# A change to a kernel

A Trainium2 kernel in raw Bass. Each change is traced through the code before it is run; then its result is given, and at the end why.

## The inputs

From the reference program:

~~~python
kernel_name = 'mk_conv_seq_d2_conv_nchw64_r4_cb755f'
~~~

The reference program's inputs, by name, type and shape:

~~~text
x: float32 [32, 16, 56, 56]
L0_conv_beta: float32 [16]
L1_conv_w_off: float32 [27, 16, 3, 3]
L1_conv_b_off: float32 [27]
L1_conv_w: float32 [16, 16, 3, 3]
L1_conv_b: float32 [16]
L1_conv_gamma: float32 [16]
L1_conv_beta: float32 [16]
~~~

## The kernel

This version passes the check below. Parts that the changes do not touch are left out, as marked.

~~~python
import concourse.bass as bass
from concourse import mybir
from contextlib import ExitStack
B, C, H, W = 32, 16, 56, 56
O = 16
KK = 9
HW = H * W
M_ALL = B * HW
GROUPS = 4
GB = B // GROUPS
PADW = W + 2
PADHW = (H + 2) * PADW
PAIRS = B // 2
UNIT_ROWS = 4
UNITS = H // UNIT_ROWS
N_UNITS = PAIRS * UNITS
UPX = UNIT_ROWS * W
WIN = 8
N_WIN = 15
BASE_WIN = 7
BASE_SHIFT = 4
STAGE_ROWS = UNIT_ROWS + 2 + WIN - 1
TOP = 64
NEAR = 2 * WIN
XT_ROWS = TOP + H + TOP
# ... lines 26 to 34 stand in the diff
Y_KINDS = 2 * WIN
VIEWS = H + 2
VIEW_ROWS = VIEWS + WIN - 1
STEPS = VIEWS // 2
SPAN = 19
LEFT = 6
RIGHT = 32 - LEFT
COLUMNS = tuple((first - LEFT, max(0, first - LEFT), min(W, first + RIGHT)) for first in range(0, W, SPAN))
GROUP = 5
G_SLOTS = 20
BLOCK = 8
BLOCKS = H // BLOCK
def program(nc, dr):
    fp32, f32r, i32 = mybir.dt.float32, mybir.dt.float32r, mybir.dt.int32
    ALU, ACT, AX = mybir.AluOpType, mybir.ActivationFunctionType, mybir.AxisListType
    def dram(name, offset, dims):
        return bass.AP(tensor=dr[name].tensor, offset=offset, ap=dims)
    def sub(tile, part, parts, offset, dims):
        pitch = tile[:].ap[0][0]
        return bass.AP(tensor=tile[:].tensor, offset=part * pitch + offset, ap=[[pitch, parts]] + dims)
    def peel(eng, count, body):
        body(0, False)
        with eng.Fori(1, count - 1) as it:
            body(it, False)
        body(count - 1, True)
# ... lines 60 to 63 left out
    with outer:
        def tools(stack):
            def sb(name, cols, dt=fp32, parts=128):
                return stack.enter_context(nc.sbuf_tensor(name, [parts, cols], dt))
            def ps(name, banks=1):
                return stack.enter_context(nc.psum_tensor(name, [128, 512 * banks], fp32))
            def sem(name):
                return stack.enter_context(nc.semaphore(name))
            return sb, ps, sem
        sb, ps, sem = tools(outer)
# ... lines 74 to 78 left out
        zeros = sb("zeros", XT_ROWS * C)
        image_tiles = ExitStack()
        sb, ps, sem = tools(image_tiles)
        X = sb("X", GROUPS * HW)
        XH = sb("XH", GROUPS * PADHW)
        with ExitStack() as st:
            sb, ps, sem = tools(st)
            CH = 448
            IT = GROUPS * HW // CH // 2
# ... lines 88 to 92 left out
            pix = [sb(f"pix{i}", 512, parts=112) for i in range(2)]
# ... lines 94 to 109 left out
            def _(sp):
                for g in range(GROUPS):
                    sp.dma_start(X[:, g * HW:(g + 1) * HW],
                                 dram("x", g * 128 * HW, [[HW, 128], [1, HW]])).then_inc(x_loaded[g], 16)
            @block.gpsimd
            def _(pool):
                pool.memset(XH[:, :], 0.0).then_inc(zeroed, 1)
                pool.memset(zeros[:, :], 0.0).then_inc(zeroed, 1)
                pool.wait_ge(zeroed, 2)
            @block.scalar
            def _(act):
                for tile, name in LOADS:
                    n = tile[:].shape[1]
                    act.dma_start(tile[:, :], dram(name, 0, [[n, 128], [1, n]])).then_inc(consts_loaded, 16)
# ... lines 124 to 139 left out
            def _(dve):
# ... lines 141 to 145 left out
                for g in range(GROUPS):
                    dve.wait_ge(x_loaded[g], 16)
                    last = nc.vector.reduce_sum(xs4[:, g:g + 1], X[:, g * HW:(g + 1) * HW], axis=AX.X)
# ... lines 149 to 152 left out
                for g in range(GROUPS):
                    v = X[:, g * HW:(g + 1) * HW]
# ... lines 155 to 233 left out
        with ExitStack() as st:
# ... lines 235 to 237 left out
            IT = H // ROWS
            xst = [sb(f"xst{i}", CH + W) for i in range(2)]
            xts = [sb(f"xts{i}", GB * ROWS * C, parts=W) for i in range(2)]
# ... lines 241 to 248 left out
            def _(pe):
                pe.wait_ge(padded, 2)
                def lead(c, g, yb):
                    wait(pe, with_beta, c - 1)
                    nc.tensor.matmul(ps_w[g % 2][:, 0:CH], wm[:, :], sub(X, 0, 128, g * HW + yb * CH, [[1, CH]]),
# ... lines 254 to 302 left out
            def _(sp):
                for first in (TOP - NEAR, TOP + H):
                    sp.dma_start(dram("xt", first * C, [[XT_ROW, W], [W * XT_ROW, B], [1, NEAR * C]]),
                                 sub(zeros, 0, W, 0, [[0, B], [1, NEAR * C]])).then_inc(stored_pads, 16)
                for row in (0, H + 1):
                    sp.dma_start(dram("xh", row * PADW, [[PADHW, 128], [128 * PADHW, GROUPS], [1, PADW]]),
                                 sub(XH, 0, 128, row * PADW, [[PADHW, GROUPS], [1, PADW]])).then_inc(stored_xh, 16)
                def body(yb, last):
                    for g in range(GROUPS):
                        sp.wait_ge(sorted_, yb * GROUPS + g + 1)
                        sp.dma_start(dram("xt", g * GB * W * XT_ROW + (TOP + yb * ROWS) * C,
# ... lines 314 to 316 left out
                        sp.dma_start(dram("xh", g * 128 * PADHW + (yb * ROWS + 1) * PADW, [[PADHW, 128], [1, ROWS * PADW]]),
# ... lines 318 to 325 left out
        with ExitStack() as st:
# ... lines 327 to 329 left out
            HALF = H // 2
            NCH = HALF // ROWS
# ... lines 332 to 334 left out
            x3 = [sb(f"x3{i}", H * PADW) for i in range(2)]
            om = [sb(f"om{i}", HALF * W) for i in range(2)]
# ... lines 337 to 342 left out
            def _(sp):
                sp.dma_start(woff[:, :], dram("woff", 0, [[3 * 2 * 32, 128], [1, 3 * 2 * 32]])).then_inc(w_loaded, 16)
                sp.dma_start(boff[:, :], dram("boff", 0, [[1, 128], [1, 1]])).then_inc(w_loaded, 16)
                def body(it, last):
                    for b in range(2):
                        pair = 2 * it + b
                        wait(sp, convolved, (pair - 1) * NCH)
                        for dy in range(3):
                            sp.dma_start(sub(x3[b], dy * 2 * C, 2 * C, 0, [[1, H * PADW]]),
                                         dram("xh", pair * 2 * C * PADHW + dy * PADW,
                                              [[PADHW, 2 * C], [1, H * PADW]])).then_inc(x3_loaded[b], 16)
# ... lines 354 to 359 left out
            def _(pe):
                pe.wait_ge(w_loaded, 32)
                pe.wait_ge(x3_padded, 2)
                def body(it, last):
                    for b in range(2):
                        pair = 2 * it + b
                        pe.wait_ge(x3_loaded[b], 48 * (it + 1))
                        for ch in range(NCH):
                            n = pair * NCH + ch
                            wait(pe, biased, n - 1)
                            for kx in range(3):
                                for j in range(4):
                                    i, h = j // 2, j % 2
                                    m = nc.tensor.matmul(ps_o[ch % 2][32 * j:32 * j + 32, 0:CH],
                                                         woff[:, (2 * kx + i) * 32:(2 * kx + i + 1) * 32],
                                                         sub(x3[b], 0, 128, (h * HALF + ch * ROWS) * PADW + kx,
# ... lines 376 to 380 left out
            def _(act):
                act.wait_ge(w_loaded, 32)
                def body(it, last):
                    for b in range(2):
                        pair = 2 * it + b
                        wait(act, om_stored[b], 64 * it)
                        for ch in range(NCH):
                            n = pair * NCH + ch
                            act.wait_ge(convolved, n + 1)
                            nc.scalar.activation(om[b][:, ch * CH:(ch + 1) * CH], ps_o[ch % 2][:, 0:CH],
                                                 ACT.Identity, bias=boff[:, 0:1]).then_inc(biased, 1)
                        act.wait_ge(biased, (pair + 1) * NCH)
                        for j in range(4):
                            i, h = j // 2, j % 2
                            act.dma_start(dram("om", (pair * 2 + i) * OM_IMG + h * HALF * W, [[HW, 32], [1, HALF * W]]),
                                          sub(om[b], 32 * j, 32, 0, [[1, HALF * W]])).then_inc(om_stored[b], 16)
                peel(act, PAIRS // 2, body)
                for b in range(2):
                    act.wait_ge(om_stored[b], 64 * PAIRS // 2)
        with ExitStack() as st:
            sb, ps, sem = tools(st)
            RPC = DCH // W
            HALF = DCH // 2
            oy = [sb(f"oy{i}", DCH) for i in range(2)]
            ox = [sb(f"ox{i}", DCH) for i in range(2)]
            logit = [sb(f"logit{i}", DCH) for i in range(2)]
            mask = [sb(f"mask{i}", DCH) for i in range(2)]
# ... lines 408 to 415 stand in the diff
            px_stored = [sem(f"px_stored{i}") for i in range(2)]
# ... lines 417 to 422 stand in the diff
                return sub(tile, 0, 128, 0, [[W, 2], [2 * W, RPC // 2], [1, W]])
            def sorted_rows(tile, first=0):
                return sub(tile, 0, 128, first * DCH, [[HALF, 2], [W, RPC // 2], [1, W]])
            @block.sync
# ... lines 427 to 453 stand in the diff
                    wait(act, low, n - 1)
                    nc.scalar.activation(sorted_rows(mask[b]), by_parity(logit[b]), ACT.Sigmoid).then_inc(masked, 1)
                    for r in range(WIN):
                        a = nc.scalar.activation(sorted_rows(tent_y[b], r), by_parity(oy[b]), ACT.Abs, bias=shift[:, r:r + 1])
                    a.then_inc(distant, 1)
                def back(n):
                    b = n % 2
                    act.wait_ge(scaled, n + 1)
                    wait(act, stored[b], 32 * (n // 2))
                    nc.scalar.copy(kinds(parts[b], 0, WIN), kinds(tent_y[b], 0, WIN)).then_inc(high, 1)
                def store(n):
# ... lines 465 to 490 stand in the diff
                        r = nc.vector.tensor_reduce(sub(ranges[k], 0, 128, n * RPC, [[1, RPC]]),
                                                    sub(tile, 0, 128, 0, [[W, RPC], [1, W]]), axis=AX.X, op=op)
                    r.then_inc(ranged, 1)
                    dve.wait_ge(distant, n + 1)
                    nc.vector.tensor_scalar(tent_y[b][:, :], tent_y[b][:, :], 1.0, 1.0,
                                            ALU.min, ALU.subtract).then_inc(capped, 1)
                    dve.wait_ge(capped, n + 1)
                    dve.wait_ge(masked, n + 1)
                    nc.vector.tensor_tensor(kinds(tent_y[b], 0, WIN), kinds(tent_y[b], 0, WIN),
                                            sub(mask[b], 0, 128, 0, [[0, WIN], [1, DCH]]), ALU.mult).then_inc(scaled, 1)
                    dve.wait_ge(high, n + 1)
                    nc.vector.tensor_tensor(kinds(parts[b], WIN, WIN), kinds(tent_y[b], 0, WIN),
                                            kinds(parts[b], 0, WIN).bitcast(fp32), ALU.subtract).then_inc(low, 1)
        with ExitStack() as st:
            sb, ps, sem = tools(st)
            ROW = TAPS_PX
            IMAGE = VIEW_ROWS * C
            sel32 = sb("sel32", 128)
            sel = sb("sel", 128, f32r)
            conv_w = sb("conv_w", KK * 32)
            conv_b = sb("conv_b", 1)
            at = sb("at", 1)
            stage = sb("stage", len(COLUMNS) * IMAGE)
            rows = [sb(f"rows{b}", KK * GROUP * W, f32r) for b in range(2)]
            place = [sb(f"place{b}", KK * GROUP * W) for b in range(2)]
# ... lines 516 to 526 left out
            rows_loaded = [sem(f"rows_loaded{b}") for b in range(2)]
            place_loaded = [sem(f"place_loaded{b}") for b in range(2)]
# ... lines 529 to 533 left out
            BATCHES = tuple((first, min(GROUP, STEPS - first)) for first in range(0, STEPS, GROUP))
            block = st.enter_context(nc.Block())
            def columns(v):
                first = 2 if v >= H + 1 else 1 if v >= H else 0
                end = 1 if v == 0 else 2 if v == 1 else 3
                return first * 3 * W, end * 3 * W
            def both(p):
                return columns(2 * p)[0], columns(2 * p + 1)[1]
            def two(tile, pitch, v, offset=0):
                lo, hi = columns(v)
                return sub(tile, 0, 128, offset + lo, [[pitch, 2], [1, hi - lo]])
            def taps(tile, part, parts, p, lo, hi):
                return sub(tile[p // GROUP % 2], part, parts, lo // W * GROUP * W + p % GROUP * W,
                           [[GROUP * W, (hi - lo) // W], [1, W]])
            def slot(v):
                return v % G_SLOTS * 2 * ROW
            def ahead(it, p, last):
                if p < STEPS:
                    return it, p
                return None if last else (it + 1, p - STEPS)
            def block_of(it, p):
                if p == BLOCK // 2:
                    return None
                at = (it, (p - BLOCK // 2 - 1) // (BLOCK // 2)) if p > BLOCK // 2 else (it - 1, BLOCKS - 1)
                if isinstance(at[0], int) and at[0] < 0:
                    return None
                return at + ((p - BLOCK // 2 - 1) % (BLOCK // 2) if p > BLOCK // 2 else p,)
            @block.sync
            def _(sp):
                def load_rows(pair, n):
                    first, count = BATCHES[n]
# ... lines 565 to 582 stand in the diff
                        for j, (x0, lo, hi) in enumerate(COLUMNS):
                            sp.dma_start(sub(stage, 32 * g + lo - x0, hi - lo, j * IMAGE + first * C, [[1, count * C]]),
                                         dram("xt", ((pair * 2 + g % 2) * W + lo) * XT_ROW + (TOP - 5 + first) * C,
                                              [[XT_ROW, hi - lo], [1, count * C]])).then_inc(stage_loaded[c], 16)
                def store(pair, n, blk):
                    sp.wait_ge(res_ready, n + 1)
                    for j in range(4):
                        i, h = j // 2, j % 2
                        sp.dma_start(dram("conv", (pair * 2 + i) * O * HW + (blk * BLOCK + h * UNIT_ROWS) * W,
                                          [[HW, O], [1, UPX]]), res[32 * j:32 * j + O, :]).then_inc(res_stored, 16)
                sp.wait_ge(cleared, 3)
                load_rows(0, 0)
                for c in range(len(BANDS)):
                    load_stage(0, c)
                def body(it, last):
                    for p in range(STEPS):
                        if p % GROUP == 0:
                            n = p // GROUP + 1
                            if n < len(BATCHES) or not last:
                                wait(sp, even_spread, STEPS * it + p)
                                load_rows(it + n // len(BATCHES), n % len(BATCHES))
                        for c, (first, count) in enumerate(BANDS):
                            if p == (min(first + count, VIEWS) - 1) // 2 and not last:
                                sp.wait_ge(sampled, STEPS * it + p + 1)
                                load_stage(it + 1, c)
                        if done := block_of(it, p):
                            if done[2] == BLOCK // 2 - 1:
                                store(done[0], BLOCKS * done[0] + done[1], done[1])
                peel(sp, PAIRS, body)
                store(PAIRS - 1, BLOCKS * PAIRS - 1, BLOCKS - 1)
                sp.wait_ge(res_stored, 64 * BLOCKS * PAIRS)
            @block.gpsimd
            def _(pool):
                for tile in (stage[:, :], rows[0][:, :].bitcast(fp32), rows[1][:, :].bitcast(fp32)):
                    pool.memset(tile, 0.0).then_inc(cleared, 1)
            @block.tensor
            def _(pe):
                pe.wait_ge(cast, 1)
                pe.wait_ge(consts_loaded, 16 * len(LOADS))
# ... lines 622 to 628 stand in the diff
                    lo, hi = columns(2 * p)
                    for i in range(2):
                        m = nc.tensor.matmul(ps_even_y[:, i * 512 + lo:i * 512 + hi], sel[32 * i:32 * i + 32, :],
                                             taps(rows, 32 * i, 32, p, lo, hi), start=True, stop=True)
                    m.then_inc(even_spread, 1)
                def spread_odd(it, p, i):
                    n = STEPS * it + p
                    wait(pe, odd_kept, 2 * n + i)
                    lo, hi = columns(2 * p + 1)
                    g = 2 + i
                    nc.tensor.matmul(ps_odd_y[:, lo:hi], sel[32 * g:32 * g + 32, :], taps(rows, 32 * g, 32, p, lo, hi),
                                     start=True, stop=True).then_inc(odd_spread, 1)
                def sample(it, p):
                    n = STEPS * it + p
                    for c, (first, count) in enumerate(BANDS):
                        if p == max(0, (first - WIN + 1) // 2):
                            pe.wait_ge(stage_loaded[c], 16 * 4 * len(COLUMNS) * (it + 1))
                    pe.wait_ge(tent_ready, n + 1)
                    wait(pe, even_kept, n)
                    wait(pe, odd_weighted, n)
                    for j, (x0, x_lo, x_hi) in enumerate(COLUMNS):
                        first, count = SPAN * j, min(SPAN, W - SPAN * j)
                        for g in range(4):
                            i, v = g % 2, 2 * p + g // 2
                            lo, hi = columns(v)
                            dims = [[W, (hi - lo) // W], [1, count]]
                            m = nc.tensor.matmul(sub(ps_v[g // 2], 0, 128, i * 512 + lo + first, dims),
                                                 stage[32 * g:32 * g + 32, j * IMAGE + v * C:j * IMAGE + (v + WIN) * C],
                                                 sub(tent_x[p % 3], 32 * g, 32, lo + first, dims), start=True, stop=True)
                    m.then_inc(sampled, 1)
                def reduce(it, blk, t):
# ... lines 660 to 662 left out
                    for k in range(2 * t, KK if t == BLOCK // 2 - 1 else 2 * t + 2):
                        ky = k // 3
                        for piece in range(2):
                            for j in range(4):
                                i, h = j // 2, j % 2
                                v = BLOCK * blk + UNIT_ROWS * h + ky
                                whole = min(UNIT_ROWS, G_SLOTS - v % G_SLOTS)
                                first, count = ((0, whole), (whole, UNIT_ROWS - whole))[piece]
                                if count:
                                    m = nc.tensor.matmul(
                                        ps_r[32 * j:32 * j + 32, first * W:(first + count) * W],
                                        conv_w[:, k * 32:(k + 1) * 32],
                                        sub(G, 0, 128, slot(v + first) + i * ROW + k * W, [[2 * ROW, count], [1, W]]),
                                        start=(k == 0), stop=(k == KK - 1), skip_group_check=True)
                        if k == KK - 1:
# ... lines 678 to 684 left out
                        sample(it, p)
                        spread_even(it, p)
                        if to:
                            rows_ready(*to)
                            spread_odd(*to, 0)
                        if at := block_of(it, p):
                            if at[2] == 0:
                                pe.wait_ge(even_weighted, STEPS * at[0] + BLOCK // 2 * (at[1] + 1) + 1)
                            reduce(*at)
                        if to:
                            spread_odd(*to, 1)
                peel(pe, PAIRS, body)
                pe.wait_ge(even_weighted, STEPS * PAIRS)
                for t in range(BLOCK // 2):
                    reduce(PAIRS - 1, BLOCKS - 1, t)
            @block.scalar
            def _(act):
                for tile, name in LOADS:
                    n = tile[:].shape[1]
                    act.dma_start(tile[:, :], dram(name, 0, [[n, 128], [1, n]])).then_inc(consts_loaded, 16)
                act.wait_ge(consts_loaded, 16 * len(LOADS))
                nc.scalar.copy(sel[:, :], sel32[:, :]).then_inc(cast, 1)
                def distance(it, p):
# ... lines 708 to 714 stand in the diff
                                         taps(place, 0, 128, p, lo, hi), ACT.Abs, bias=at[:, 0:1]).then_inc(distant, 1)
                def keep_odd(it, p, i):
                    n = STEPS * it + p
                    act.wait_ge(odd_spread, 2 * n + i + 1)
                    if i == 0:
                        wait(act, odd_weighted, n - 1)
                    lo, hi = columns(2 * p + 1)
                    nc.scalar.copy(odd_y[p % 3][:, i * ROW + lo:i * ROW + hi], ps_odd_y[:, lo:hi]).then_inc(odd_kept, 1)
                def keep_even(it, p):
                    n = STEPS * it + p
                    act.wait_ge(sampled, n + 1)
                    wait(act, even_weighted, n - 1)
                    nc.scalar.copy(two(even_v[p % 3], ROW, 2 * p), two(ps_v[0], 512, 2 * p)).then_inc(even_kept, 1)
                def result(n):
                    act.wait_ge(reduced, n + 1)
                    wait(act, res_stored, 64 * n)
                    nc.scalar.activation(res[:, :], ps_r[:, 0:UPX], ACT.Identity, bias=conv_b[:, 0:1]).then_inc(res_ready, 1)
                distance(0, 0)
                keep_odd(0, 0, 0)
                distance(0, 1)
                keep_odd(0, 0, 1)
                def body(it, last):
                    for p in range(STEPS):
# ... lines 738 to 790 left out
        with ExitStack() as st:
# ... lines 792 to 796 left out
            ranges = sb("ranges", len(RANGES) * 2 * KK * H, parts=PAIRS)
            unit_range = sb("unit_range", len(RANGES) * UNITS, parts=PAIRS)
            wide = sb("wide", 2 * UNITS, parts=PAIRS)
            bounds = sb("bounds", 2 * N_WIN, parts=PAIRS)
            need = sb("need", 2 * PU, parts=PAIRS)
            flags = sb("flags", FLAGS + 2, parts=PAIRS)
            tables = sb("tables", 2 * TABLE, parts=1)
            needed, ordinal = (tables[0:1, k * TABLE:(k + 1) * TABLE] for k in range(2))
            all_flags = sb("all_flags", PAIRS * FLAGS, parts=1)
            turn_of = sb("turn_of", TABLE, i32, parts=1)
            any_unit = sb("any_unit", N_UNITS, i32, parts=1)
            any_pair = sb("any_pair", PAIRS, i32, parts=1)
            outside_at = sb("outside_at", N_WIN, i32, parts=1)
            outside_at32 = sb("outside_at32", N_WIN, parts=1)
            far_any = sb("far_any", 1, parts=1)
            any_far = sb("any_far", 1, i32, parts=1)
            xsel = sb("xsel", 5 * 128, parts=64)
            xwin_bias = sb("xwin_bias", N_WIN)
            xconv_w = sb("xconv_w", KK * 32)
            xstage = [sb(f"xstage{i}", STAGE_ROWS * C) for i in range(2)]
            xrows = sb("xrows", KK * UPX, parts=64)
# ... lines 818 to 821 left out
            before, added_to = sb("before", UPX // 2), sb("added_to", UPX // 2)
# ... lines 823 to 830 left out
            def windows(eng, work):
                eng.wait_ge(S["x_tables"], 5)
                with eng.Fori(0, PAIRS) as pair:
                    some = eng.value_load(any_pair[0:1, bass.ds(pair, 1)], min_val=0, max_val=1)
                    with eng.If(some > 0):
                        with eng.Fori(0, UNITS) as u:
                            some_u = eng.value_load(any_unit[0:1, bass.ds(pair * UNITS + u, 1)], min_val=0, max_val=1)
                            with eng.If(some_u > 0):
                                with eng.Fori(0, N_WIN) as win:
                                    turn = eng.value_load(turn_of[0:1, bass.ds((pair * UNITS + u) * N_WIN + win, 1)],
                                                          min_val=0, max_val=TABLE)
                                    with eng.If(turn > 0):
                                        work(turn, pair, u, win)
# ... lines 844 to 846 left out
            def conv_quarters(tile, pair, u):
                for j in range(4):
                    i, h = j // 2, j % 2
                    yield (dram("conv", (pair * 2 + i) * O * HW + u * UPX + h * (UPX // 2), [[HW, O], [1, UPX // 2]]),
                           sub(tile, 32 * j, O, 0, [[1, UPX // 2]]))
            @block.sync
            def _(sp):
                for k, name in enumerate(RANGES):
                    n = 2 * KK * H
                    sp.dma_start(sub(ranges, 0, PAIRS, k * n, [[1, n]]), dram(name, 0, [[n, PAIRS], [1, n]])).then_inc(S["x_ranges"], 16)
                sp.dma_start(bounds[:, :], dram("bounds", 0, [[2 * N_WIN, PAIRS], [1, 2 * N_WIN]])).then_inc(S["x_ranges"], 16)
                sp.wait_ge(S["x_step"], 15)
                sp.dma_start(dram("needed", 0, [[PU, PAIRS], [1, PU]]), need[:, PU:]).then_inc(S["x_need_stored"], 16)
                sp.dma_start(dram("needed", TABLE, [[FLAGS, PAIRS], [1, FLAGS]]), flags[:, 0:FLAGS]).then_inc(S["x_need_stored"], 16)
                sp.wait_ge(S["x_need_stored"], 32)
                sp.dma_start(all_flags[:, :], dram("needed", TABLE, [[PAIRS * FLAGS, 1], [1, PAIRS * FLAGS]])
                             ).then_inc(S["x_need_loaded"], 16)
                sp.dma_start(needed, dram("needed", 0, [[TABLE, 1], [1, TABLE]])).then_inc(S["x_need_loaded"], 16)
# ... lines 865 to 867 left out
                with sp.If(far > 0):
                    for a, z in ((0, TOP - NEAR), (TOP + H + NEAR, XT_ROWS)):
                        sp.dma_start(dram("xt", a * C, [[XT_ROW, W], [W * XT_ROW, B], [1, (z - a) * C]]),
                                     sub(zeros, 0, W, 0, [[0, B], [1, (z - a) * C]])).then_inc(S["x_pads"], 16)
                    sp.wait_ge(S["x_pads"], 32)
                sp.nop()
                def work(turn, pair, u, win):
                    for i in range(2):
                        sp.dma_start(sub(xstage[i], 64 * i, W, 0, [[1, STAGE_ROWS * C]]),
                                     dram("xt", (pair * 2 + i) * W * XT_ROW + (TOP - 1 - 60 + u * UNIT_ROWS + win * WIN) * C,
                                          [[XT_ROW, W], [1, STAGE_ROWS * C]])).then_inc(S["x_loaded"], 16)
                    for part, kind in ((0, 1), (2, 0), (32, 2)):
                        sp.dma_start(sub(xrows, part, 2, 0, [[UPX, KK], [1, UPX]]),
                                     dram("om", pair * 2 * OM_IMG + kind * KK * HW + u * UPX,
                                          [[OM_IMG, 2], [HW, KK], [1, UPX]])).then_inc(S["x_loaded"], 16)
                    for there, here in conv_quarters(before, pair, u):
                        sp.dma_start(here, there).then_inc(S["x_before"], 16)
                    sp.wait_ge(S["x_added"], turn)
                    sp.sem_inc(S["x_turn"], 1)
                    for there, here in conv_quarters(added_to, pair, u):
                        sp.dma_start(there, here).then_inc(S["x_stored"], 16)
# ... lines 889 to 896 left out
            def _(dve):
# ... lines 898 to 903 left out
                n = 2 * KK * H
                for k, op in enumerate((ALU.max, ALU.min, ALU.max, ALU.min)):
                    step(nc.vector.tensor_reduce(unit_range[:, k * UNITS:(k + 1) * UNITS],
                                                 sub(ranges, 0, PAIRS, k * n, [[UNIT_ROWS, UNITS], [H, 2 * KK], [1, UNIT_ROWS]]),
                                                 axis=AX.XY, op=op))
                for k, op, bound in ((0, ALU.is_gt, float(RIGHT - SPAN - 1)), (1, ALU.is_lt, float(1 - LEFT))):
# ... lines 910 to 921 left out
                for k, first in enumerate((0, BASE_WIN + 2)):
                    step(nc.vector.tensor_reduce(flags[:, FLAGS + k:FLAGS + k + 1],
                                                 sub(need, 0, PAIRS, PU + first, [[N_WIN, UNITS], [1, BASE_WIN - 1]]),
# ... lines 925 to 938 left out
                def work(turn, pair, u, win):
# ... lines 940 to 963 left out
            def _(act):
                for tile, name in ((xsel, "xsel"), (xwin_bias, "win_bias"), (xconv_w, "conv_w"), (outside, "outside"),
                                   (outside_at32, "outside_at")):
                    parts, n = tile[:].shape
                    act.dma_start(tile[:, :], dram(name, 0, [[n, parts], [1, n]])).then_inc(S["x_consts"], 16)
                act.wait_ge(S["x_cleared"], 5)
                act.dma_start(xrows[4:6, :], dram("xfixed", 0, [[KK * UPX, 2], [1, KK * UPX]])).then_inc(S["x_fixed"], 16)
                act.wait_ge(S["x_consts"], 80)
                def work(turn, pair, u, win):
# ... lines 973 to 982 left out
            def _(pe):
# ... lines 984 to 986 left out
                taps = lambda q: sub(xrows, 0, 64, q * W, [[UPX, KK], [1, W]])
                def work(turn, pair, u, win):
                    pe.wait_ge(S["x_loaded"], 80 * turn)
                    pe.wait_ge(S["x_masked"], turn)
                    for q in range(UNIT_ROWS):
# ... lines 992 to 1000 left out
                        for i in range(2):
                            for ky in range(3):
                                m = nc.tensor.matmul(xps_v[:, i * 512 + ky * 3 * W:i * 512 + (ky + 1) * 3 * W],
                                                     xstage[i][:, (q + ky) * C:(q + ky + WIN) * C],
                                                     xtent[:, ky * 3 * W:(ky + 1) * 3 * W], start=True, stop=True)
                        m.then_inc(Q["x_sampled"][q], 1)
                    pe.wait_ge(Q["x_weighted"][UNIT_ROWS - 1], turn)
                    for k in range(KK):
                        for j in range(4):
                            i, h = j // 2, j % 2
                            m = nc.tensor.matmul(xps_r[32 * j:32 * j + 32, 0:UPX // 2], xconv_w[:, k * 32:(k + 1) * 32],
                                                 sub(xG, 0, 128, (i * UNIT_ROWS + 2 * h) * ROW + k * W, [[ROW, 2], [1, W]]),
                                                 start=(k == 0), stop=(k == KK - 1))
                    m.then_inc(S["x_reduced"], 1)
                windows(pe, work)
        with ExitStack() as st:
            sb, ps, sem = tools(st)
            CH = 448
            NCH = GROUPS * HW // CH
            PER = HW // CH
# ... lines 1021 to 1023 left out
            X = sb("conv_out", GROUPS * HW)
            XH = sb("image", GROUPS * PADHW)
            y = [sb(f"y{i}", HW) for i in range(2)]
            ps_s = [ps("ps_mean"), ps("ps_var")]
            loaded = [sem(f"conv_loaded{g}") for g in range(GROUPS)]
# ... lines 1029 to 1034 left out
            def _(sp):
                for g in range(GROUPS):
                    sp.dma_start(X[:, g * HW:(g + 1) * HW],
                                 dram("conv", g * 128 * HW, [[HW, 128], [1, HW]])).then_inc(loaded[g], 16)
                for g in range(GROUPS):
                    sp.dma_start(XH[:, g * PADHW:(g + 1) * PADHW],
                                 dram("xh", g * 128 * PADHW, [[PADHW, 128], [1, PADHW]])).then_inc(image_loaded[g], 16)
                for g in range(GROUPS):
                    sp.wait_ge(added, g + 1)
                    sp.dma_start(dram("out", g * 128 * HW, [[HW, 128], [1, HW]]), y[g % 2][:, :]).then_inc(out_stored[g % 2], 16)
# ... lines 1045 to 1053 left out
            def _(act):
# ... lines 1055 to 1057 left out
                for g in range(GROUPS):
                    wait(act, out_stored[g % 2], 16 * (g // 2))
                    nc.scalar.activation(y[g % 2][:, :], X[:, g * HW:(g + 1) * HW], ACT.Relu, scale=t[:, 8:9],
                                         bias=t[:, 10:11]).then_inc(activated, 1)
            @block.vector
            def _(dve):
# ... lines 1064 to 1068 left out
                for c in range(NCH):
                    if c % PER == 0:
                        dve.wait_ge(loaded[c // PER], 16)
# ... lines 1072 to 1080 left out
                step(nc.vector.tensor_scalar(t[:, 3:4], ps_s[1][:, 0:1], 1.0 / GB, 1e-5, ALU.mult, ALU.add))
                dve.wait_ge(act_step, 1)
                step(nc.vector.reciprocal(t[:, 5:6], t[:, 4:5]))
                step(nc.vector.scalar_tensor_tensor(t[:, 6:7], t[:, 5:6], t[:, 3:4], t[:, 4:5],
                                                    ALU.mult, ALU.add))
                step(nc.vector.reciprocal(t[:, 7:8], t[:, 6:7]))
                step(nc.vector.tensor_scalar(t[:, 8:9], t[:, 7:8], 2.0, vecs[:, 1:2], ALU.mult, ALU.mult))
                step(nc.vector.tensor_tensor(t[:, 9:10], t[:, 0:1], t[:, 8:9], ALU.mult))
                step(nc.vector.tensor_tensor(t[:, 10:11], vecs[:, 2:3], t[:, 9:10], ALU.subtract))
                for g in range(GROUPS):
                    dve.wait_ge(image_loaded[g], 16)
                    dve.wait_ge(activated, g + 1)
                    nc.vector.tensor_tensor(y[g % 2][:, :].rearrange("p (r w) -> p r w", w=W),
                                            y[g % 2][:, :].rearrange("p (r w) -> p r w", w=W),
                                            sub(XH, 0, 128, g * PADHW + PADW + 1, [[PADW, H], [1, W]]),
                                            ALU.add).then_inc(added, 1)
def shape_constants():
    import numpy as np
    f = np.float32
    p = np.arange(128)
    img, ch = p // C, p % C
    eye = np.eye(128, dtype=f)
    out = {"ident": eye, "same_image": (img[:, None] == img[None]).astype(f),
           "same_channel": (ch[:, None] == ch[None]).astype(f), "eps_eye": (1e-5 * eye).astype(f),
# ... lines 1105 to 1112 stand in the diff
    at = (np.arange(KK) % 3 - 1)[:, None] + np.arange(W)[None]
    xsel = np.zeros((64, 5, 128), f)
    for i in range(2):
        xsel[i, 0, 64 * i:64 * i + 64] = 1.0
        xsel[2 + i, 1 + i, :] = 1.0
        xsel[32 + i, 3 + i, :] = 1.0
    xsel[4, 0, :] = 1.0
    xsel[5, 0, :] = -(m % 64)
    out["xsel"] = xsel.reshape(64, 5 * 128)
    xfixed = np.ones((2, KK, UNIT_ROWS, W), f)
    xfixed[0] = at[:, None, :]
    out["xfixed"] = xfixed.reshape(2, KK * UPX)
    out["win_bias"] = -(WIN * np.arange(N_WIN)[None, :] - 60 + (p // C)[:, None]).astype(f)
    start = np.minimum(np.arange(W) // SPAN, len(COLUMNS) - 1) * SPAN
    off = p[:, None] % 64 - start[None]
    outside = np.ones((128, 2, KK, W), f)
    outside[:, 0] = ((off < -LEFT) | (off >= RIGHT))[:, None]
    out["outside"] = outside.reshape(128, 2 * TAPS_PX)
    out["outside_at"] = np.where(np.arange(N_WIN) == BASE_WIN, 0, TAPS_PX).astype(f).reshape(1, N_WIN)
    big = 3e38
    j = np.arange(N_WIN)
    start = WIN * j - 60
    hi = np.where(j > BASE_WIN, start - 1, big).astype(f)
    lo = np.where(j < BASE_WIN, start + WIN, -big).astype(f)
    out["bounds"] = np.broadcast_to(np.stack([hi, lo])[None], (PAIRS, 2, N_WIN)).copy().reshape(PAIRS, 2 * N_WIN)
    return out
def kernel(x, L0_conv_beta, L1_conv_w_off, L1_conv_b_off, L1_conv_w, L1_conv_b, L1_conv_gamma, L1_conv_beta):
    import numpy as np
    import concourse.bacc as bacc
    from concourse.bass_utils import run_bass_kernel_spmd
    f = np.float32
    arrays = shape_constants()
    arrays["x"] = np.ascontiguousarray(x)
    w_off, w = np.asarray(L1_conv_w_off), np.asarray(L1_conv_w)
    tile = lambda v: np.tile(np.asarray(v), GB)
    vecs = np.zeros((128, 4), f)
    for n, v in enumerate((L0_conv_beta, L1_conv_gamma, L1_conv_beta)):
        vecs[:, n] = tile(v)
    arrays["vecs"] = vecs
    woff = np.zeros((4, 2, C, 3, 2, 32), f)
    boff = np.zeros((4, 32), f)
    for i in range(2):
        woff[:3, i, :, :, i, :3 * KK] = w_off.transpose(2, 1, 3, 0)
    boff[:, :3 * KK] = np.asarray(L1_conv_b_off)[None]
    arrays["woff"] = woff.reshape(128, 3 * 2 * 32)
    arrays["boff"] = boff.reshape(128, 1)
    conv_w = np.zeros((WIN, C, KK, 32), f)
    conv_w[:, :, :, :O] = w.reshape(O, C, KK).transpose(1, 2, 0)[None]
    arrays["conv_w"] = conv_w.reshape(128, KK * 32)
    conv_b = np.zeros((4, 32), f)
    conv_b[:, :O] = np.asarray(L1_conv_b)[None]
    arrays["conv_b"] = conv_b.reshape(128, 1)
    nc = bacc.Bacc("TRN2", target_bir_lowering=False, num_devices=1)
# ... lines 1166 to 1172 stand in the diff
    program(nc, dr)
    r = run_bass_kernel_spmd(nc, [{f"in_{n}": a for n, a in arrays.items()}], core_ids=[0])
    return r.results[0]["out"]
~~~

## The check

Each version is built for the chip and then run in the instruction-level simulator with its race detector on. The run must end, and the outputs must be finite and agree with the reference within bounds. A version can fail by a data race, a semaphore race, a deadlock, NaN or inf, wrong values, a read of memory that it has not written, or a refusal by the build. The simulator fills memory that was never written with NaN and refuses most reads of bytes that still belong to an earlier tile. The race detector takes semaphore waits and drains, with what follows from them, as order. Queue order serves between TensorE's matmuls and transposes, except in the row-tile case below; on another engine it does not order a compute instruction's write after an earlier compute instruction's read, whatever the distance. It also counts as data races, when nothing orders them, two engines on one PSUM bank and 32-partition quadrant, reads included; two matmuls from different row tiles of one tiling mode into one bank and quadrant; and two Pool instructions in which different Q7 cores both read or both write the same 16 partitions, the cores being counted from each operand's start partition. A wait on an engine's compute instruction covers its earlier compute instructions. Most reads of SBUF or PSUM bytes last written under another tensor's name are refused, padding included.

## Change 1, to the kernel above

~~~diff
--- before.py
+++ after.py
@@ -26,9 +26,11 @@
 XT_ROW = XT_ROWS * C
 PLANE = B * KK * HW
 OM_IMG = 32 * HW
-DENSE = PLANE // 128
-DCH = 784
-CHUNKS = DENSE // DCH
+DCH = HW // 4
+HALF_IMG = HW // 2
+TAP_STRIDE = B * HALF_IMG
+PARITY_STRIDE = KK * TAP_STRIDE + W
+KIND_STRIDE = 2 * PARITY_STRIDE
 RANGES = ("oy_max", "oy_min", "ox_max", "ox_min")
 NT = 10
 TAPS_PX = KK * W
@@ -408,8 +410,8 @@
             px = [sb(f"px{i}", DCH) for i in range(2)]
             tent_y = [sb(f"tent_y{i}", WIN * DCH) for i in range(2)]
             parts = [sb(f"parts{i}", Y_KINDS * DCH, f32r) for i in range(2)]
-            shift, column, tap_shift = sb("shift", WIN), sb("column", W), sb("tap_shift", CHUNKS)
-            ranges = [sb(n, DENSE // W) for n in RANGES]
+            shift, column = sb("shift", WIN), sb("column", W)
+            ranges = [sb(n, KK * RPC) for n in RANGES]
             grid_loaded = sem("grid_loaded")
             loaded = [sem(f"loaded{i}") for i in range(2)]
             stored = [sem(f"stored{i}") for i in range(2)]
@@ -417,6 +419,10 @@
             masked, distant, placed, capped, scaled, ranged, high, low, ranges_stored = [sem(n) for n in (
                 "masked", "distant", "placed", "capped", "scaled", "ranged", "high", "low", "ranges_stored")]
             block = st.enter_context(nc.Block())
+            def there(tap, q):
+                ky = tap // 3
+                parity = (q + ky) % 2
+                return parity * PARITY_STRIDE + tap * TAP_STRIDE + (q + ky - parity) // 2 * W
             def kinds(tile, first, count):
                 return sub(tile, 0, 128, first * DCH, [[DCH, count], [1, DCH]])
             def by_parity(tile):
@@ -427,27 +433,27 @@
             def _(sp):
                 sp.dma_start(shift[:, :], dram("shift", 0, [[WIN, 128], [1, WIN]])).then_inc(grid_loaded, 16)
                 sp.dma_start(column[:, :], dram("column", 0, [[W, 128], [1, W]])).then_inc(grid_loaded, 16)
-                sp.dma_start(tap_shift[:, :], dram("tap_shift", 0, [[CHUNKS, 128], [1, CHUNKS]])).then_inc(grid_loaded, 16)
-                for n in range(CHUNKS):
+                for n in range(KK):
                     b = n % 2
                     wait(sp, low, n - 1)
                     for tile, kind in ((logit[b], 2), (oy[b], 0), (ox[b], 1)):
-                        sp.dma_start(tile[:, :], dram("om", kind * KK * HW + n * DCH,
-                                                      [[OM_IMG, B], [DENSE, 128 // B], [1, DCH]])).then_inc(loaded[b], 16)
+                        sp.dma_start(tile[:, :], dram("om", (kind * KK + n) * HW,
+                                                      [[OM_IMG, B], [DCH, 4], [1, DCH]])).then_inc(loaded[b], 16)
                     sp.wait_ge(placed, n + 1)
                     for q in range(2):
-                        sp.dma_start(dram("px", q * PLANE // 2 + n * HALF, [[DENSE // 2, 128], [1, HALF]]),
+                        sp.dma_start(dram("px", there(n, q), [[HALF, 128], [1, HALF]]),
                                      px[b][:, q * HALF:(q + 1) * HALF]).then_inc(px_stored[b], 16)
-                sp.wait_ge(ranged, CHUNKS)
-                for tile, name in zip(ranges, RANGES):
-                    sp.dma_start(dram(name, 0, [[DENSE // W, 128], [1, DENSE // W]]), tile[:, :]).then_inc(ranges_stored, 16)
+                    sp.wait_ge(ranged, n + 1)
+                    for tile, name in zip(ranges, RANGES):
+                        sp.dma_start(dram(name, n * H, [[KK * H, B], [RPC, 4], [1, RPC]]),
+                                     tile[:, n * RPC:(n + 1) * RPC]).then_inc(ranges_stored, 16)
                 for b in range(2):
-                    sp.wait_ge(stored[b], 32 * ((CHUNKS + 1 - b) // 2))
-                    sp.wait_ge(px_stored[b], 32 * ((CHUNKS + 1 - b) // 2))
-                sp.wait_ge(ranges_stored, 16 * len(RANGES))
+                    sp.wait_ge(stored[b], 32 * ((KK + 1 - b) // 2))
+                    sp.wait_ge(px_stored[b], 32 * ((KK + 1 - b) // 2))
+                sp.wait_ge(ranges_stored, 16 * KK * len(RANGES))
             @block.scalar
             def _(act):
-                act.wait_ge(grid_loaded, 48)
+                act.wait_ge(grid_loaded, 32)
                 def front(n):
                     b = n % 2
                     act.wait_ge(loaded[b], 48 * (n // 2 + 1))
@@ -465,26 +471,26 @@
                     b = n % 2
                     act.wait_ge(low, n + 1)
                     for q in range(2):
-                        act.dma_start(dram("parts", q * PLANE // 2 + n * HALF, [[DENSE // 2, 128], [PLANE, Y_KINDS], [1, HALF]]),
+                        act.dma_start(dram("parts", there(n, q), [[HALF, 128], [KIND_STRIDE, Y_KINDS], [1, HALF]]),
                                       sub(parts[b], 0, 128, q * HALF, [[DCH, Y_KINDS], [1, HALF]]).bitcast(fp32)
                                       ).then_inc(stored[b], 16)
                 front(0)
-                for n in range(CHUNKS):
-                    if n + 1 < CHUNKS:
+                for n in range(KK):
+                    if n + 1 < KK:
                         front(n + 1)
                     back(n)
                     store(n)
             @block.vector
             def _(dve):
-                dve.wait_ge(grid_loaded, 48)
-                for n in range(CHUNKS):
+                dve.wait_ge(grid_loaded, 32)
+                for n in range(KK):
                     b = n % 2
                     dve.wait_ge(loaded[b], 48 * (n // 2 + 1))
                     wait(dve, px_stored[b], 32 * (n // 2))
                     for q in range(2):
                         x = nc.vector.scalar_tensor_tensor(sub(px[b], 0, 128, q * HALF, [[W, RPC // 2], [1, W]]),
                                                            sub(ox[b], 0, 128, q * W, [[2 * W, RPC // 2], [1, W]]),
-                                                           tap_shift[:, n:n + 1],
+                                                           float(n % 3 - 1),
                                                            sub(column, 0, 128, 0, [[0, RPC // 2], [1, W]]), ALU.add, ALU.add)
                     x.then_inc(placed, 1)
                     for k, (tile, op) in enumerate(((oy[b], ALU.max), (oy[b], ALU.min), (ox[b], ALU.max), (ox[b], ALU.min))):
@@ -565,18 +571,14 @@
                     b = n % 2
                     for parity in range(2):
                         for i in range(2):
-                            g = 2 * parity + i
-                            for ky in range(3):
-                                q = (parity - ky) % 2
-                                there = (q * PLANE // 2 + (pair * 2 + i) * (KK * HW // 2) + ky * 3 * (HW // 2)
-                                         + (first + (0, parity - 1, -1)[ky]) * W)
-                                here = ky * 3 * GROUP * W
-                                sp.dma_start(sub(place[b], 32 * g, 32, here, [[GROUP * W, 3], [1, count * W]]),
-                                             dram("px", there, [[0, 32], [HW // 2, 3], [1, count * W]])
-                                             ).then_inc(place_loaded[b], 16)
-                                sp.dma_start(sub(rows[b], 32 * g, Y_KINDS, here, [[GROUP * W, 3], [1, count * W]]).bitcast(fp32),
-                                             dram("parts", there, [[PLANE, Y_KINDS], [HW // 2, 3], [1, count * W]])
-                                             ).then_inc(rows_loaded[b], 16)
+                            part = 64 * parity + 32 * i
+                            there = parity * PARITY_STRIDE + (pair * 2 + i) * HALF_IMG + first * W
+                            sp.dma_start(sub(place[b], part, 32, 0, [[GROUP * W, KK], [1, count * W]]),
+                                         dram("px", there, [[0, 32], [TAP_STRIDE, KK], [1, count * W]])
+                                         ).then_inc(place_loaded[b], 16)
+                            sp.dma_start(sub(rows[b], part, Y_KINDS, 0, [[GROUP * W, KK], [1, count * W]]).bitcast(fp32),
+                                         dram("parts", there, [[KIND_STRIDE, Y_KINDS], [TAP_STRIDE, KK], [1, count * W]])
+                                         ).then_inc(rows_loaded[b], 16)
                 def load_stage(pair, c):
                     first, count = BANDS[c]
                     for g in range(4):
@@ -622,7 +624,7 @@
                 def rows_ready(it, p):
                     if p % GROUP == 0:
                         n = p // GROUP
-                        pe.wait_ge(rows_loaded[n % 2], 16 * 12 * (len(BATCHES) // 2 * it + n // 2 + 1))
+                        pe.wait_ge(rows_loaded[n % 2], 16 * 4 * (len(BATCHES) // 2 * it + n // 2 + 1))
                 def spread_even(it, p):
                     n = STEPS * it + p
                     wait(pe, even_weighted, n)
@@ -708,7 +710,7 @@
                     n = STEPS * it + p
                     if p % GROUP == 0:
                         k = p // GROUP
-                        act.wait_ge(place_loaded[k % 2], 16 * 12 * (len(BATCHES) // 2 * it + k // 2 + 1))
+                        act.wait_ge(place_loaded[k % 2], 16 * 4 * (len(BATCHES) // 2 * it + k // 2 + 1))
                     wait(act, tent_ready, n - 1)
                     lo, hi = both(p)
                     nc.scalar.activation(sub(dist_x[p % 3], 0, 128, lo, [[W, (hi - lo) // W], [1, W]]),
@@ -1105,8 +1107,6 @@
            "shrink": (0.9 + 0.1 * eye).astype(f)}
     out["shift"] = np.broadcast_to(BASE_SHIFT - np.arange(WIN, dtype=f), (128, WIN)).copy()
     out["column"] = np.broadcast_to((np.arange(W) % SPAN).astype(f), (128, W)).copy()
-    first = (np.arange(128) % (128 // B) * DENSE)[:, None] + np.arange(CHUNKS)[None] * DCH
-    out["tap_shift"] = (first // HW % 3 - 1).astype(f)
     out["at"] = (LEFT - p % 32).astype(f).reshape(128, 1)
     m = np.arange(128)
     out["sel"] = ((p[:, None] % 32 < Y_KINDS) & (p[:, None] % WIN == m[None] // C)).astype(f)
@@ -1166,7 +1166,7 @@
     fp32 = mybir.dt.float32
     dr = {n: nc.dram_tensor(f"in_{n}", a.shape, fp32, kind="ExternalInput").ap() for n, a in arrays.items()}
     for name, size, dt in (("xt", B * W * XT_ROW, fp32), ("xh", B * C * PADHW, fp32), ("om", B * OM_IMG, fp32),
-                           ("parts", Y_KINDS * PLANE, fp32), ("px", PLANE, fp32), *((n, PLANE // W, fp32) for n in RANGES),
+                           ("parts", Y_KINDS * KIND_STRIDE, fp32), ("px", KIND_STRIDE, fp32), *((n, PLANE // W, fp32) for n in RANGES),
                            ("conv", B * O * HW, fp32), ("needed", N_UNITS * N_WIN + PAIRS * (UNITS + 2), fp32)):
         dr[name] = nc.dram_tensor(f"scratch_{name}", (size,), dt, kind="Internal").ap()
     dr["out"] = nc.dram_tensor("out", (B, O, H, W), fp32, kind="ExternalOutput").ap()
~~~

### Trace

1. The diff, hunk by hunk.
   - Constants: `DENSE` and `CHUNKS` go. `DCH = HW // 4` stays 784. `HALF_IMG` = 1568, `TAP_STRIDE` = 50176, `PARITY_STRIDE` = 9·50176 + 56 = 451640, `KIND_STRIDE` = 903280.
   - Third-phase tiles: `tap_shift` goes; `ranges` is `KK * RPC` = 126 wide.
   - A helper `there(tap, q)` gives a DRAM offset.
   - SP: loads `om` per tap, stores `px` through `there`, stores ranges per tap; the final waits change.
   - ACT: `grid_loaded` 32, `parts` stored through `there`, loops over `KK`.
   - DVE: `grid_loaded` 32, an immediate in place of `tap_shift`.
   - Sampling phase `load_rows`: one `place` and one `rows` DMA per (parity, i).
   - PE and ACT waits go from 12 to 4 DMAs per batch.
   - Host: `tap_shift` array removed; `parts` and `px` scratch resized.

2. Loads. Formerly each partition held 7056 contiguous elements in nine chunks. Now partition p = 4·image + quarter loads quarter `[DCH, 4]` of tap n at `(kind * KK + n) * HW`. For kind 2, tap 8, image 31 the end is 31·`OM_IMG` + 27·3136, inside the 32-row image of `om`. Each partition holds RPC = 14 whole rows beginning at an even row, so local parity q equals image-row parity. This closes.

3. Is the immediate right? Every partition now holds tap n, and `float(n % 3 - 1)` is kx − 1, which the removed host expression gave for `first // HW % 3 - 1`. An fp32 immediate is legal as a scalar operand. `grid_loaded` receives two DMAs, 32 in all, matching both waits.

4. Ranges. `ranges` tile width was 7056/56 = 126, and is 9·14 = 126. The DRAM address is 504·image + 56·n + 14·quarter, the natural [image][tap][row] order, as the old flat partition order gave. The reader in the exact phase keeps `[H, 2 * KK]` steps. The store of chunk n reads columns 14n to 14n+13 after `sp.wait_ge(ranged, n + 1)`. DVE increments `ranged` on the fourth reduction, which covers the earlier three. Later chunks write other columns. Total `ranges_stored` is 16·9·4 = 576, as awaited.

5. Can the new `ranged` wait deadlock? In trip 0 DVE issues `placed`, then the reductions, with no printed wait on SP between. SP then goes on to load n = 1. `front(1)` on ACT needs that load, and SP at n = 1 waits only on `low` ≥ 0. In trip 2 SP waits for `low` ≥ 1, which needs `masked` and `distant` from chunk 0 and `front(1)` before `back(0)`; both loads are already issued. No cycle.

6. Waits per batch. `load_rows` now issues 2 parities × 2 images = 4 DMAs on each of `place_loaded[b]` and `rows_loaded[b]`, so 64 per batch. `BATCHES` has six entries (29 steps by 5), three per buffer and pair. At it = 0, n = 0 the wait is 64; at it = 15, n = 5 it is 64·48 = 3072, the total. The reuse wait on `even_spread` is unchanged. This agrees.

7. Layout written. `there(tap, q)`, for view parity 0: ky = 0 takes q = 0 with shift 0; ky = 1 takes q = 1 with shift (1+1)/2 = 1 row; ky = 2 takes q = 0 with shift 1. For parity 1: ky = 0 (q = 1) shift 0, ky = 1 (q = 0) shift 0, ky = 2 (q = 1) shift 1. Partition p writes 392 elements at p·392, so image b begins at 1568·b. View row v is found at v // 2 within it. The values land where `load_rows` reads them: `parity * PARITY_STRIDE + img * HALF_IMG + first * W` with tap step 50176.

8. Do writes overlap between taps? A shifted tap runs from 56 to 50232 of its region, spilling 56 elements into the next. Parity 0: taps 3 to 8 are all shifted, so tap 3's spill fills tap 4's first row without collision. Tap 8 ends at 9·50176 + 56 = `PARITY_STRIDE`. Parity 1: only taps 6 to 8 are shifted, and tap 8 ends at `KIND_STRIDE`. No overlap and no access past the tensor.

9. Are there holes? Parity 0: tap 2 is unshifted and ends at 3·50176 = 150528. Tap 3 is shifted and begins at 150584. Elements 150528 to 150583 are written by no printed DMA, in `px` and in every kind of `parts`. Parity 1: tap 5 ends at 451640 + 301056 and tap 6 begins 56 later, a second hole. Both tensors are `kind="Internal"` scratch, and no fill of them appears in the printed lines or in the changed hunks.

10. Is a hole read? `load_rows(0, 0)`: pair 0, first = 0, count = 5, parity 0, i = 0 gives `there` = 0. The DMA takes nine taps of 280 elements at step 50176. Tap 3 starts at 150528, exactly the hole. The same holds for `parts`, and for parity 1 at tap 6. At the other end, pair 15, i = 1, first = 25, count = 4: tap 2 of parity 0 has row 28 of image 31 at 2·50176 + 31·1568 + 28·56 = 150528, the hole again.

11. Did the old addresses touch unwritten elements? For image 0, ky = 1, parity 0 the offset was 3·1568 − 56, the last row of tap 2 of the same image. For ky = 0 the 29th row was the next tap's first. All of these were stored values, so the holes are new.

12. Does anything compute on the hole? The matmuls use `columns(0)` = (0, 3W), so only taps 0 to 2 at v = 0. ACT's `distance(0, 0)` uses `both(0)` = (0, `columns(1)[1]`) = (0, 6W) over `sub`-style `taps(place, 0, 128, ...)`, all 128 partitions. Partitions 0 to 31, tap 3, row 0 carry the never-written row. So the ACTIVATE takes NaN too, if the DMA was let through. The later per-view columns would keep these out of the sampled sums, but the reads have already happened.

13. Weighing. Data placement, counts, ordering and bounds all close. What remains is certain on every schedule: the first `place` DMA of the sampling phase reads 56 elements of scratch `px` that nothing wrote, and the first `distance` consumes them. The forecast is a failure as a read of never-written memory, with a NaN on the way as the same fault's other face. The doubt left is whether unused boundary values are tolerated.

Verdict before the run: it reads memory that it has not written, or goes out of bounds (chance of passing: 20 in 100).

### Result

The version produced NaN or inf.

~~~text
NonfiniteError: scratch_px has 1792 nan elements, 2.2222222222222223%
~~~

## Trying a fix

Steps 9 and 10 found it. The 1792 NaN in `scratch_px` are 32 copies of `W` = 56 hole elements; 2.22% of 32·9·280 = 80640 is the first `place` load. Both tensors need all their holes filled, which keeps the single strided load per parity and image.

~~~diff
--- before.py
+++ after.py
@@ -434,4 +434,9 @@
                 sp.dma_start(shift[:, :], dram("shift", 0, [[WIN, 128], [1, WIN]])).then_inc(grid_loaded, 16)
                 sp.dma_start(column[:, :], dram("column", 0, [[W, 128], [1, W]])).then_inc(grid_loaded, 16)
+                hole, apart = 3 * TAP_STRIDE, PARITY_STRIDE + 3 * TAP_STRIDE
+                sp.dma_start(dram("px", hole, [[apart, 2], [1, W]]),
+                             sub(zeros, 0, 2, 0, [[1, W]])).then_inc(ranges_stored, 16)
+                sp.dma_start(dram("parts", hole, [[KIND_STRIDE, Y_KINDS], [apart, 2], [1, W]]),
+                             sub(zeros, 0, Y_KINDS, 0, [[0, 2], [1, W]])).then_inc(ranges_stored, 16)
                 for n in range(KK):
                     b = n % 2
@@ -451,5 +456,5 @@
                     sp.wait_ge(stored[b], 32 * ((KK + 1 - b) // 2))
                     sp.wait_ge(px_stored[b], 32 * ((KK + 1 - b) // 2))
-                sp.wait_ge(ranges_stored, 16 * KK * len(RANGES))
+                sp.wait_ge(ranges_stored, 16 * (KK * len(RANGES) + 2))
             @block.scalar
             def _(act):
~~~

The fills cover 150528 and `PARITY_STRIDE` + 301056, 56 elements each, in `px` and all 16 kinds of `parts`. They touch no stored tap, so need no order against those stores. `zeros` is still live, as its use in the exact phase shows. The final wait becomes 608, matching 38 DMAs, and precedes the sampling loads. The remaining risk is a second fault in the new layout that the NaN hid; steps 7 and 8 argue against one. Chance of passing: 90 in 100.

The patched version passed the check.

The check passes, so the NaN at the `place` load is gone. The `parts` fill was not tested alone, and nothing was run on a chip. The patch removes what the check reported: every element that `load_rows` reads is now stored. By the printed code it changes no value that a result uses. It adds two small DMAs on `ranges_stored` and no wait, and gives up no part of the change. Loading just the taps that each view uses would take more DMAs at the ends. By the printed lines it would also need `place` cleared, since `distance` reads every tap of `both(p)` on all 128 partitions; this was not run.

## Why change 1 failed

The rule is the check's: memory that was never written holds NaN, and the run objects to a DMA whose source contains it, whether or not a result depends on the values.

Before the change the stores filled the dense planes of `px` and `parts` without gaps. `load_rows` made the shift when it read, so each offset fell on a stored row.

On a chip the bytes would be stale. The printed matmuls bound taps by `columns(v)`, which drops the hole's taps at views 0, 1, 56 and 57. ACT's `both(p)` reads some, yet they stay in columns that no printed matmul takes. So likely only the checker objects (not run; lines between are left out). The zeros make unused inputs finite and change no result.

The trace in hindsight. The forecast named the wrong kind of failure, but from the real cause. Steps 9 and 10 decided it.

Step 1 is false in "Third-phase tiles": they belong to the fourth `with ExitStack() as st` block. Step 13 is false in "a failure as a read of never-written memory": the run reports NaN, raised over that read. Step 11's offset 3·1568 − 56 leaves out `q * PLANE // 2` = 451584, since q is 1 there; the row it names and its conclusion stand.

The result settles step 13's doubt whether unused boundary values are tolerated: they are not. Step 12 on later use of the NaN passes over left-out lines. The patched version's pass bears out the placement and the counts of steps 6 to 8.

To carry over. When a scratch layout in DRAM gives neighbouring regions different shifts, list where each region's writes end and the next begin, and test the first and last block loads against every gap, even for values that no later matmul uses.
